# A change to a kernel

A Trainium2 kernel in Tile for eight cores. Each change is traced through the code before it is run; then its result is given, and at the end why.

## The inputs

From the reference program:

~~~python
kernel_name = 'mk_flamingo_gated_d1_seqx_r2_16b317'
~~~

The reference program's inputs, by name, type and shape, before any split over the cores:

~~~text
x: bfloat16 [16, 256, 1024]
ctx_1024: bfloat16 [16, 256, 512]
mask_Bx1x2048_ff1: bfloat16 [16, 1, 1024]
mask_Bx1x1024_ff1: bfloat16 [16, 1, 512]
g_xattn: bfloat16 [1]
g_ffn: bfloat16 [1]
L0_xattn_wq: bfloat16 [256, 256]
L0_xattn_bq: bfloat16 [256]
L0_xattn_wk: bfloat16 [256, 256]
L0_xattn_bk: bfloat16 [256]
L0_xattn_wv: bfloat16 [256, 256]
L0_xattn_bv: bfloat16 [256]
L0_xattn_wo: bfloat16 [256, 256]
L0_xattn_bo: bfloat16 [256]
L0_xattn_gamma: bfloat16 [256]
L0_xattn_beta: bfloat16 [256]
L0_ffn_w1: bfloat16 [1024, 1024]
L0_ffn_w3: bfloat16 [1024, 1024]
L0_ffn_w2: bfloat16 [1024, 1024]
L0_ffn_wr: bfloat16 [8, 1024]
~~~

## The kernel

This version passes the check below.

~~~python
import numpy as np
import ml_dtypes
import concourse.bass as bass
import concourse.tile as tile
from concourse import mybir
from concourse.libnrt import CoreAddress, get_dma_mask_from_physical, logical_to_physical_core_id
AF = mybir.ActivationFunctionType
ALU = mybir.AluOpType
AX = mybir.AxisListType
BF = mybir.dt.bfloat16
F32 = mybir.dt.float32
ENG = mybir.EngineType
EPS = 1e-5
CORES = ("core_a", "core_b", "hbm")
def input_shard_spec():
    return {
        "x": (CORES, None, None),
        "ctx_1024": (CORES, None, None),
        "mask_Bx1x2048_ff1": (CORES, None, None),
        "mask_Bx1x1024_ff1": (CORES, None, None),
        "L0_ffn_w1": (CORES, None),
        "L0_ffn_w3": (CORES, None),
        "L0_ffn_w2": (CORES, None),
    }
def _rank0_route(arm):
    lg = arm.logical
    base = lg - lg % 8
    phys = [logical_to_physical_core_id(base + q, arm.node_id_4) for q in range(8)]
    mine = get_dma_mask_from_physical(int(arm) % 128, phys[0])
    bits = {q: bin(get_dma_mask_from_physical(phys[q], phys[0])).count("1") for q in range(1, 8)}
    far = {q: int(n < 16) for q, n in bits.items()}
    tot = [sum(n for q, n in bits.items() if far[q] == f) for f in range(2)]
    ca = CoreAddress.from_physical(phys[0])
    return lg % 8, dict(pid=ca.pnc, routing_id=ca.rid, dma_engine_mask=mine), far, tot
def kernel(tc, ins, outs):
    nc = tc.nc
    out = outs[0]
    x, ctx = ins["x"], ins["ctx_1024"]
    mask, mcond = ins["mask_Bx1x2048_ff1"], ins["mask_Bx1x1024_ff1"]
    cen = (np.eye(256) - 1.0 / 256).reshape(2, 128, 256).transpose(1, 0, 2).reshape(128, 512)
    ident_d = nc.inline_tensor(np.eye(128).astype(ml_dtypes.bfloat16), name="identd")
    cen_d = nc.inline_tensor(cen.astype(ml_dtypes.bfloat16), name="cend")
    iota_d = nc.inline_tensor(np.tile(np.arange(8.0), (128, 1)).astype(np.float32), name="iotad")
    with (
        tc.tile_pool(name="per", bufs=1) as P,
        tc.tile_pool(name="wk", bufs=2) as K,
        tc.tile_pool(name="psm", bufs=2, space=bass.MemoryType.PSUM) as PSM,
        tc.tile_pool(name="psz", bufs=2, space=bass.MemoryType.PSUM) as PSZ,
        tc.tile_pool(name="psh", bufs=4, space=bass.MemoryType.PSUM) as PSH,
        tc.manual_schedule(),
    ):
        def pm(shape, dt, name):
            return PSM.tile(shape, dt, name=name, tag="m")
        def pz(shape, dt, name):
            return PSZ.tile(shape, dt, name=name, tag="z")
        def ph(shape, dt, name):
            return PSH.tile(shape, dt, name=name, tag="h")
        V, S, G_, T = nc.vector, nc.scalar, nc.gpsimd, nc.tensor
        S.preload_act_table_set("natural_log_exp_and_others")
        ctx_sb = P.tile([128, 2, 2, 512], BF, name="ctx_sb")
        x_sb = [P.tile([128, 2, 1024], BF, name=f"x_sb{b}", tag=f"xh{b}") for b in range(2)]
        wst = P.tile([128, 4, 2, 256], BF, name="wst")
        rows = P.tile([28, 128], BF, name="rows")
        mrow8 = P.tile([8, 128], BF, name="mrow8")
        ident_t = P.tile([128, 128], BF, name="ident_t")
        cen_t = P.tile([128, 512], BF, name="cen_t")
        iota_t = P.tile([128, 8], F32, name="iota_t")
        qkb = P.tile([128, 512], BF, name="qkb")
        maskr = P.tile([128, 2, 1024], BF, name="maskr")
        betar = P.tile([128, 256], BF, name="betar")
        gam = P.tile([128, 256], BF, name="gam")
        g2 = P.tile([128, 2], BF, name="g2")
        wnat = [K.tile([128, 1024], BF, name=f"wnat{i}", tag="wnat", bufs=2) for i in range(3)]
        wr_nat = P.tile([8, 1024], BF, name="wr_nat")
        ident = ident_t[:]
        cen_sb = cen_t[:].rearrange("p (c o) -> p c o", c=2)
        def wload(e, i, n):
            e.dma_start(out=wst[:, i], in_=ins["L0_xattn_" + n][:].rearrange("(oc p) c -> p oc c", p=128))
        def bload(e, dst, src):
            e.dma_start(out=dst, in_=src.rearrange("(cc p) t -> p cc t", p=128))
        def vload(e, dst, n):
            e.dma_start(out=dst, in_=ins["L0_xattn_" + n][:].rearrange("(a p) -> a p", p=128))
        wTs = [K.tile([128, 8, 128], BF, name=f"wTs{i}", tag="wTs", bufs=2) for i in range(3)]
        wTb = [P.tile([128, 8, 8, 128], BF, name=f"wTb{i}") for i in range(3)]
        recv = P.tile([128, 7, 2, 2, 2, 512], BF, name="recv")
        usend = P.tile([128, 2, 32], F32, name="usend")
        urecv = [P.tile([128, 8, 32], F32, name=f"urecv{h}") for h in range(2)]
        shared = [*[w[:] for w in wTb], recv[:], *[u[:] for u in urecv]]
        cm = tc.collective(replica_groups=[list(range(8))], shared_outs=shared, sems=13)
        cc_ = cm.__enter__()
        s_w, s_u, s_x = cc_.sems[0:3], cc_.sems[3:5], cc_.sems[5:13]
        zeros = P.tile([128, 512], BF, name="zeros")
        V.memset(zeros[:], 0.0)
        V.memset(qkb[:], 0.0)
        V.memset(betar[:], 0.0)
        V.memset(maskr[:], 0.0)
        wload(nc.sync, 0, "wq")
        wload(S, 1, "wk")
        nc.sync.dma_start(out=ident_t[:], in_=ident_d[:, :])
        S.dma_start(out=mrow8[:], in_=mcond[:].rearrange("b o (j p) -> (b o j) p", p=128))
        nc.sync.dma_start(out=wnat[0][:], in_=ins["L0_ffn_w1"][:, :])
        bload(nc.sync, ctx_sb[:, 0], ctx[0])
        G_.dma_start(out=g2[:, 0:1], in_=ins["g_xattn"][:].partition_broadcast(128))
        G_.dma_start(out=g2[:, 1:2], in_=ins["g_ffn"][:].partition_broadcast(128))
        G_.dma_start(out=qkb[0:1, 0:256], in_=ins["L0_xattn_bq"][:].unsqueeze(0))
        G_.dma_start(out=qkb[0:1, 256:512], in_=ins["L0_xattn_bk"][:].unsqueeze(0))
        G_.dma_start(out=betar[0:1, :], in_=ins["L0_xattn_beta"][:].unsqueeze(0))
        bload(nc.sync, x_sb[0][:], x[0])
        wload(nc.sync, 2, "wo")
        nc.sync.dma_start(out=cen_t[:], in_=cen_d[:, :])
        wload(nc.sync, 3, "wv")
        G_.dma_start(out=maskr[0:1], in_=mask[:].rearrange("b o t -> o b t"))
        G_.dma_start(out=gam[:], in_=ins["L0_xattn_gamma"][:].partition_broadcast(128))
        vload(G_, rows[0:2, :], "bv")
        vload(G_, rows[2:4, :], "bo")
        G_.dma_start(out=rows[4:20, :], in_=mask[:].rearrange("b o (j p) -> (b o j) p", p=128))
        bload(nc.sync, ctx_sb[:, 1], ctx[1])
        bload(nc.sync, x_sb[1][:], x[1])
        nc.sync.dma_start(out=wnat[1][:], in_=ins["L0_ffn_w3"][:, :])
        nc.sync.dma_start(out=wr_nat[:], in_=ins["L0_ffn_wr"][:, :])
        nc.sync.dma_start(out=iota_t[:], in_=iota_d[:, :])
        eps_t = P.tile([128, 1], F32, name="eps_t")
        V.memset(eps_t[:], EPS)
        nhalf = P.tile([128, 2], F32, name="nhalf")
        V.memset(nhalf[:], -0.5)
        none2 = P.tile([128, 2], F32, name="none2")
        V.memset(none2[:], -1.0)
        scr = P.tile([1, 4], F32, name="scr")
        ones = P.tile([128, 128], BF, name="ones")
        pb = [P.tile([128, 2, 128], BF, name=f"pb{b}") for b in range(2)]
        row0 = P.tile([128, 128], BF, name="row0")
        warm = ph([128, 512], F32, "warm")
        def fill(n):
            for _ in range(n):
                T.matmul(warm[:], lhsT=zeros[:, 0:128], rhs=zeros[:], start=True, stop=True)
        fill(9)
        wst6 = P.tile([128, 8, 6], F32, name="wst6")
        wmv = P.tile([128, 8, 2], F32, name="wmv")
        wrs = P.tile([128, 8], F32, name="wrs")
        wn = P.tile([128, 4, 2, 256], BF, name="wn")
        def rsqrt_act(dst, src, scale=1.0):
            S.activation(dst, src, AF.Ln, bias=eps_t[:], scale=scale)
            S.activation(dst, dst, AF.Exp, scale=-0.5)
        def wstats(i):
            for k in (2 * i, 2 * i + 1):
                V.bn_stats(wst6[:, k], wst[:, i, k % 2])
            for k in (2 * i, 2 * i + 1):
                V.bn_aggr(wmv[:, k], wst6[:, k])
        def wnorm(e, i):
            for k in (2 * i, 2 * i + 1):
                e.tensor_scalar(wn[:, i, k % 2], wst[:, i, k % 2], wmv[:, k, 0:1], wrs[:, k : k + 1], ALU.subtract, ALU.mult)
        wqkT = P.tile([128, 2, 512], BF, name="wqkT")
        woT = P.tile([128, 2, 256], BF, name="woT")
        mc = P.tile([128, 24], F32, name="mc")
        cols = P.tile([128, 4], BF, name="cols")
        wsum = P.tile([128, 1], F32, name="wsum")
        w1c = P.tile([128, 1024], BF, name="w1c")
        qk = [K.tile([128, 4, 512], BF, name=f"qk{b}", tag="qk", bufs=3) for b in range(2)]
        def qk_stage(b, j, e, pool=pm):
            q_ps = pool([128, 512], F32, "q_ps")
            for c in range(2):
                T.matmul(q_ps[:], lhsT=ctx_sb[:, b, c, j * 128 : j * 128 + 128], rhs=wqkT[:, c], start=(c == 0), stop=False)
            T.matmul(q_ps[:], lhsT=row0[:], rhs=qkb[:], start=False, stop=True)
            m = mc[:, b * 4 + j : b * 4 + j + 1]
            if e is S:
                S.activation(qk[b][:, j], q_ps[:], AF.Copy, scale=m)
            else:
                V.tensor_scalar(qk[b][:, j], q_ps[:], m, None, ALU.mult)
        def s_stage(b):
            s_ps = pm([128, 2, 32], F32, "s_ps")
            for g in range(2):
                for j in range(4):
                    for i in range(4):
                        h = g * 128 + i * 32
                        T.matmul(s_ps[32 * i : 32 * i + 32, g], lhsT=qk[b][:, j, h : h + 32], rhs=qk[b][:, j, 256 + h : 256 + h + 32], start=(j == 0), stop=(j == 3), tile_position=(0, 32 * i))
            return s_ps
        def s_exp(s_ps):
            mx = K.tile([128, 2], F32, name="mx")
            V.reduce_max(mx[:], s_ps[:], axis=AX.X)
            sm = K.tile([128, 2, 32], F32, name="sm")
            V.tensor_tensor(sm[:], s_ps[:], mx[:].unsqueeze(2).to_broadcast([128, 2, 32]), ALU.subtract)
            S.activation(sm[:], sm[:], AF.Exp, scale=1.0 / 90.0)
            return sm
        def s_fin(b, sm):
            se = K.tile([128, 2], F32, name="se")
            V.reduce_sum(se[:], sm[:], axis=AX.X)
            V.reciprocal(se[:], se[:])
            for i in range(4):
                sl = slice(32 * i, 32 * i + 32)
                V.tensor_tensor(pb[b][sl, :, 32 * i : 32 * i + 32], sm[sl], se[sl].unsqueeze(2).to_broadcast([32, 2, 32]), ALU.mult)
        xmv = [K.tile([128, 2, 2], F32, name=f"xmv{b}", tag="xmv") for b in range(2)]
        xr = [K.tile([128, 2], F32, name=f"xr{b}", tag="xr") for b in range(2)]
        xmu = [K.tile([128, 2, 2], BF, name=f"xmu{b}", tag="xmu") for b in range(2)]
        def xstat(b, c):
            xs6 = K.tile([128, 2, 6], F32, name="xs6")
            for h in range(2):
                V.bn_stats(xs6[:, h], x_sb[b][:, c, h * 512 : h * 512 + 512])
            V.bn_aggr(xmv[b][:, c], xs6[:])
        def xmean(b):
            G_.tensor_scalar(xmu[b][:, :, 0], xmv[b][:, :, 0], -1.0, None, ALU.mult)
            G_.tensor_tensor(xmu[b][:, :, 1], xmv[b][:, :, 0], xmu[b][:, :, 0], ALU.add)
            G_.tensor_scalar(xmu[b][:, :, 1], xmu[b][:, :, 1], -1.0, None, ALU.mult)
        def rsqrt_pool(dst, src, scale):
            G_.tensor_scalar(dst, src, scale, EPS, ALU.mult, ALU.add)
            G_.tensor_tensor(dst, dst, nhalf[:], ALU.pow)
        at = [K.tile([128, 2, 256], BF, name=f"at{b}", tag="at") for b in range(2)]
        mt = [K.tile([128, 2, 256], BF, name=f"mt{b}", tag="mt") for b in range(2)]
        brow = [K.tile([128, 256], BF, name=f"brow{b}", tag="brow") for b in range(2)]
        def a_stage(b):
            a_ps = pm([128, 2, 256], F32, "a_ps")
            for g in range(2):
                T.matmul(a_ps[:, g], lhsT=pb[b][:, g], rhs=woT[:, g], start=True, stop=True)
            if b == 0:
                S.copy(at[b][:], a_ps[:])
            else:
                S.copy(at[b][:], a_ps[:])
        def m_stage(b):
            m_ps = [pm([128, 256], F32, "m_ps") for c in range(2)]
            for c in range(2):
                for g in range(2):
                    T.matmul(m_ps[c][:], lhsT=wn[:, 3, g, c * 128 : c * 128 + 128], rhs=at[b][:, g], start=(g == 0), stop=False)
                T.matmul(m_ps[c][:], lhsT=ident, rhs=cen_sb[:, c], start=False, stop=True)
            V.tensor_scalar(mt[b][:, 0], m_ps[0][:], xr[b][:, 0:1], None, ALU.mult)
            S.activation(mt[b][:, 1], m_ps[1][:], AF.Copy, scale=xr[b][:, 1:2])
            b_ps = pz([1, 256], F32, "b_ps")
            for g in range(2):
                T.matmul(b_ps[:], lhsT=cols[:, g : g + 1], rhs=at[b][:, g], start=(g == 0), stop=False)
            for g in range(2):
                T.matmul(b_ps[:], lhsT=cols[:, 2 + g : 3 + g], rhs=cen_sb[:, g], start=False, stop=False)
            return b_ps
        def b_stage(b, b_ps):
            for g in range(2):
                for q in range(2):
                    T.matmul(b_ps[:], lhsT=xmu[b][:, g, q : q + 1], rhs=mt[b][:, g], start=False, stop=(g == 1 and q == 1))
            V.tensor_copy(brow[b][0:1, :], b_ps[:])
        xbT = [K.tile([128, 8, 256], BF, name=f"xbT{b}", tag="qk", bufs=3) for b in range(2)]
        xb_ps = {}
        def xb_mm(b, jj, pool):
            p = xb_ps[b, jj] = pool([128, 2, 256], F32, "xb_ps")
            for q in range(2):
                ts = slice((2 * jj + q) * 128, (2 * jj + q) * 128 + 128)
                for c in range(2):
                    T.matmul(p[:, q, c * 128 : c * 128 + 128], lhsT=x_sb[b][:, c, ts], rhs=ident, start=(q == 0 and c == 0), stop=False)
        def xb_bias(b, jj):
            for q in range(2):
                ts = slice((2 * jj + q) * 128, (2 * jj + q) * 128 + 128)
                T.matmul(xb_ps[b, jj][:, q], lhsT=maskr[:, b, ts], rhs=betar[:], start=False, stop=(q == 1))
        def xb_evac(b, jj, e):
            (S.copy if e is S else V.tensor_copy)(xbT[b][:, 2 * jj : 2 * jj + 2], xb_ps.pop((b, jj))[:])
        xT = P.tile([128, 2, 8, 256], BF, name="xT")
        z_ps = {}
        def z_mm(b, jj):
            p = pz([128, 2, 256], F32, "z_ps")
            z_ps[b, jj] = p
            for q in range(2):
                ts = slice((2 * jj + q) * 128, (2 * jj + q) * 128 + 128)
                for c in range(2):
                    T.matmul(p[:, q], lhsT=x_sb[b][:, c, ts], rhs=mt[b][:, c], start=(q == 0 and c == 0), stop=False)
        def z_bias(b, jj):
            T.matmul(z_ps[b, jj][:], lhsT=row0[:], rhs=brow[b][:].unsqueeze(1).to_broadcast([128, 2, 256]), start=False, stop=True)
        def z_sq(b, jj, act):
            p = z_ps[b, jj]
            ss = K.tile([128, 2], F32, name="ss")
            for q in range(2):
                junk = K.tile([128, 256], BF, name="junk")
                S.activation(junk[:], p[:, q], AF.Square, accum_out=ss[:, q : q + 1])
            rm = K.tile([128, 2], F32, name="rm")
            if act:
                rsqrt_act(rm[:], ss[:], scale=1.0 / 256)
            else:
                rsqrt_pool(rm[:], ss[:], 1.0 / 256)
            return rm
        def z_y(b, jj, rm, e):
            p = z_ps.pop((b, jj))
            V.tensor_tensor(rm[:], rm[:], mc[:, 8 + b * 8 + 2 * jj : 10 + b * 8 + 2 * jj], ALU.mult)
            y = K.tile([128, 2, 256], BF, name="y")
            for q in range(2):
                V.scalar_tensor_tensor(y[:, q], p[:, q], rm[:, q : q + 1], gbc[:], ALU.mult, ALU.mult)
                if e is G_:
                    G_.tensor_tensor(xT[:, b, 2 * jj + q], y[:, q], xbT[b][:, 2 * jj + q], ALU.add)
            if e is V:
                V.tensor_tensor(xT[:, b, 2 * jj : 2 * jj + 2], y[:], xbT[b][:, 2 * jj : 2 * jj + 2], ALU.add)
        def z_post(b, jj, act, e):
            z_y(b, jj, z_sq(b, jj, act), e)
        x1 = P.tile([128, 2, 2, 2, 512], BF, name="x1")
        n6 = [K.tile([128, 2, 2, 6], F32, name=f"n6{b}", tag="n6") for b in range(2)]
        nmv = [K.tile([128, 2, 2], F32, name=f"nmv{b}", tag="nmv") for b in range(2)]
        rr = [K.tile([128, 2], F32, name=f"rr{b}", tag="rr") for b in range(2)]
        def nat(b, th, e):
            p = pm([128, 2, 4, 128], BF, "n_ps")
            for c in range(2):
                for q in range(4):
                    T.transpose(p[:, c, q], xT[:, b, 4 * th + q, c * 128 : c * 128 + 128], ident)
            (S.copy if e is S else V.tensor_copy)(x1[:, b, th].rearrange("p c (q t) -> p c q t", q=4), p[:])
        def nat_bn(b, th):
            for c in range(2):
                V.bn_stats(n6[b][:, c, th], x1[:, b, th, c])
        def nat_rs(b):
            for c in range(2):
                V.bn_aggr(nmv[b][:, c], n6[b][:, c])
            rsqrt_pool(rr[b][:], nmv[b][:, :, 1], 1.0)
        h1 = [K.tile([128, 2, 1024], BF, name=f"h1_{b}", tag="h1") for b in range(2)]
        h2 = [P.tile([128, 2, 1024], BF, name=f"h2{b}", tag=f"xh{b}") for b in range(2)]
        G = P.tile([128, 4, 8], BF, name="G")
        wrT = P.tile([128, 8, 8], BF, name="wrT")
        wrs_bc = P.tile([128, 8], F32, name="wrs_bc")
        def wr_stage():
            p = pm([128, 8, 8], BF, "wr_ps")
            for k in range(8):
                T.transpose(p[:, k], wr_nat[:, k * 128 : k * 128 + 128], ident[0:8, 0:8])
            V.tensor_copy(wrT[:], p[:])
            p = pm([128, 8], F32, "wrs_ps")
            for k in range(8):
                T.matmul(p[:], lhsT=ones[:], rhs=wrT[:, k], start=(k == 0), stop=(k == 7))
            V.tensor_copy(wrs_bc[:], p[:])
        def gate(b):
            lg_ps = pm([128, 2, 8], F32, "lg_ps")
            for t in range(2):
                for k in range(8):
                    T.matmul(lg_ps[:, t], lhsT=xT[:, b, k, t * 128 : t * 128 + 128], rhs=wrT[:, k], start=(k == 0), stop=(k == 7))
            lgs = K.tile([128, 2, 8], F32, name="lgs")
            mx8 = K.tile([128, 2, 8], F32, name="mx8")
            ix8 = K.tile([128, 2, 8], mybir.dt.uint32, name="ix8")
            for t in range(2):
                V.tensor_scalar(lgs[:, t], wrs_bc[:], nmv[b][:, t, 0:1], None, ALU.mult)
            V.tensor_tensor(lgs[:], lg_ps[:], lgs[:], ALU.subtract)
            for t in range(2):
                V.max(mx8[:, t], lgs[:, t])
            for t in range(2):
                V.max_index(ix8[:, t], mx8[:, t], lgs[:, t])
            gt = K.tile([128, 2], F32, name="gt")
            V.tensor_tensor(gt[:], mx8[:, :, 0], mx8[:, :, 1], ALU.subtract)
            V.tensor_tensor(gt[:], gt[:], rr[b][:], ALU.mult)
            S.activation(gt[:], gt[:], AF.Tanh, scale=0.5)
            ixf = K.tile([128, 2, 2], F32, name="ixf")
            V.tensor_copy(ixf[:], ix8[:, :, 0:2])
            gg = K.tile([128, 2, 2], F32, name="gg")
            V.tensor_scalar(gg[:, 0], gt[:], 0.5, 0.5, ALU.mult, ALU.add)
            V.tensor_scalar(gg[:, 1], gt[:], -0.5, 0.5, ALU.mult, ALU.add)
            oh = K.tile([128, 2, 2, 8], F32, name="oh")
            for t in range(2):
                for q in range(2):
                    V.tensor_scalar(oh[:, q, t], iota_t[:], ixf[:, t, q : q + 1], gg[:, q, t : t + 1], ALU.is_equal, ALU.mult)
            V.tensor_tensor(G[:, 2 * b : 2 * b + 2], oh[:, 0], oh[:, 1], ALU.add)
        g1 = {}
        def g1_mm(b, t, half, ks):
            if ks[0] == 0:
                g1[b, t, half] = ph([128, 4, 128], F32, "g1_ps")
            p = g1[b, t, half]
            for k in ks:
                T.matmul(p[:], lhsT=xT[:, b, k, t * 128 : t * 128 + 128], rhs=wTb[0][:, half * 4 : half * 4 + 4, k], start=(k == 0), stop=(k == 7))
        def g1_silu(b, t, half):
            p = g1.pop((b, t, half))
            S.activation(h1[b][:, t, half * 512 : half * 512 + 512], p[:], AF.Silu, scale=rr[b][:, t : t + 1])
        hT = {}
        def h_T(b, t, pool):
            p = pool([128, 8, 128], BF, "hT_ps")
            for k in range(8):
                T.transpose(p[:, k], h1[b][:, t, k * 128 : k * 128 + 128], ident)
            hT[b, t] = K.tile([128, 8, 128], BF, name="hT")
            for q in range(2):
                V.tensor_copy(hT[b, t][:, 4 * q : 4 * q + 4], p[:, 4 * q : 4 * q + 4])
        def gemm2(b, t, half, mid=None):
            p = ph([128, 4, 128], F32, "g2_ps")
            for k in range(8):
                if k == 4 and mid is not None:
                    mid()
                T.matmul(p[:], lhsT=hT[b, t][:, k], rhs=wTb[1][:, half * 4 : half * 4 + 4, k], start=(k == 0), stop=(k == 7))
            S.activation(h2[b][:, t, half * 512 : half * 512 + 512], p[:], AF.Silu)
        winc = [0, 0, 0]
        def w_tr(i, src, e, pool):
            t_ps = pool([128, 8, 128], BF, "t_ps")
            for k in range(8):
                T.transpose(t_ps[:, k], src[:, k * 128 : k * 128 + 128], ident)
            e(wTs[i][:], t_ps[:])
            winc[i] = cc_.remote_dma_broadcast_einops(wTb[i][:], wTs[i][:], remote_sem=s_w[i], repeat="R p k d -> S p R k d")
        def w_wait(i):
            cc_.wait_inc(s_w[i], winc[i], acquire=[wTb[i][:]])
        def send_x1(b, th):
            for arm in tc.SwitchCoreId([ENG.Pool], n=128):
                r, route, far, tot = _rank0_route(arm)
                if r == 0:
                    G_.memset(scr[0:1, 0:1], 0.0)
                else:
                    cc_.remote_dma(recv[:, r - 1, b, th], x1[:, b, th], remote_sem=s_x[b * 4 + th * 2 + far[r]], **route)
            for arm in tc.SwitchCoreId([ENG.Pool], n=128):
                r, route, far, tot = _rank0_route(arm)
                if r == 0:
                    for f in range(2):
                        if tot[f]:
                            cc_.wait_inc(s_x[b * 4 + th * 2 + f], tot[f], acquire=[recv[:, q - 1, b, th] for q in range(1, 8) if far[q] == f])
                else:
                    G_.memset(scr[0:1, 1:2], 0.0)
        u_ps = {}
        def u_mm(half, t):
            if t == 0:
                u_ps[half] = pm([128, 4, 8], F32, "u_ps")
                T.matmul(u_ps[half][:], lhsT=zeros[0:1, 0:128], rhs=zeros[0:1, 0:32], start=True, stop=False)
            for kk in range(4):
                T.matmul(u_ps[half][:, kk], lhsT=h2[t // 2][:, t % 2, half * 512 + kk * 128 : half * 512 + kk * 128 + 128], rhs=G[:, t], start=False, stop=(t == 3 and kk == 3))
        def u_send(half):
            V.tensor_copy(usend[:, half], u_ps[half][:].rearrange("p k e -> p (k e)"))
            inc = cc_.remote_dma_broadcast_einops(urecv[half][:], usend[:, half], remote_sem=s_u[half], repeat="R p k -> S p R k")
            cc_.wait_inc(s_u[half], inc, acquire=[urecv[half][:]])
        wstats(0)
        rsqrt_act(wrs[:, 0:2], wmv[:, 0:2, 1])
        wstats(1)
        rsqrt_act(wrs[:, 2:4], wmv[:, 2:4, 1])
        S.activation(w1c[:], wnat[0][:], AF.Copy, scale=1.0 / 1024, accum_out=wsum[:])
        wqk_ps = [pm([128, 512], BF, "wqk_ps") for cc in range(2)]
        for i in range(2):
            wnorm(V, i)
            for oc in range(2):
                for cc in range(2):
                    T.transpose(wqk_ps[cc][:, i * 256 + oc * 128 : i * 256 + oc * 128 + 128], wn[:, i, oc, cc * 128 : cc * 128 + 128], ident)
        m8_ps = pz([128, 8], BF, "m8_ps")
        T.transpose(m8_ps[:], mrow8[:], ident[0:8, 0:8])
        fill(1)
        V.memset(row0[:], 0.0)
        V.memset(row0[0:1, :], 1.0)
        V.tensor_copy(wqkT[:, 0], wqk_ps[0][:])
        S.copy(wqkT[:, 1], wqk_ps[1][:])
        V.tensor_copy(mc[:, 0:8], m8_ps[:])
        V.tensor_scalar(w1c[:], wnat[0][:], wsum[:], None, ALU.subtract)
        th = P.tile([128, 2], F32, name="th")
        G_.tensor_scalar(th[:], g2[:], 2.0, 60.0, ALU.mult, ALU.min)
        qk_stage(0, 0, S)
        S.activation(th[:], th[:], AF.Exp)
        G_.tensor_scalar(th[:], th[:], 1.0, None, ALU.add)
        G_.tensor_tensor(th[:], th[:], none2[:], ALU.pow)
        G_.tensor_scalar(th[:], th[:], -2.0, 1.0, ALU.mult, ALU.add)
        G_.tensor_scalar(betar[0:1, :], betar[0:1, :], th[0:1, 0:1], None, ALU.mult)
        qk_stage(0, 1, S)
        xstat(0, 0)
        qk_stage(0, 2, S, pz)
        qk_stage(0, 3, S, pz)
        gbc = P.tile([128, 256], BF, name="gbc")
        G_.tensor_scalar(gbc[:], gam[:], th[:, 0:1], None, ALU.mult)
        wstats(2)
        wstats(3)
        V.memset(pb[0][:], 0.0)
        fill(1)
        s_ps = s_stage(0)
        rsqrt_act(wrs[:, 4:8], wmv[:, 4:8, 1])
        sm = s_exp(s_ps)
        w_tr(0, w1c, S.copy, ph)
        xb_mm(0, 0, ph)
        xb_mm(0, 1, ph)
        xb_mm(0, 2, ph)
        wnorm(V, 2)
        wnorm(G_, 3)
        s_fin(0, sm)
        woc_ps = pm([128, 2, 256], F32, "woc_ps")
        for dc in range(2):
            for oc in range(2):
                T.matmul(woc_ps[:, dc], lhsT=wn[:, 2, oc, dc * 128 : dc * 128 + 128], rhs=cen_sb[:, oc], start=(oc == 0), stop=(oc == 1))
        S.copy(woT[:], woc_ps[:])
        xb_bias(0, 0)
        xb_bias(0, 1)
        xb_bias(0, 2)
        G_.dma_start(out=wnat[2][:], in_=ins["L0_ffn_w2"][:, :])
        x1r = P.tile([128, 256], BF, name="x1r")
        G_.memset(x1r[:], 0.0)
        xstat(0, 1)
        a_stage(0)
        rsqrt_act(xr[0][:], xmv[0][:, :, 1])
        xmean(0)
        cols_ps = pm([128, 20], BF, "cols_ps")
        T.transpose(cols_ps[:], rows[0:20, :], ident[0:20, 0:20])
        V.tensor_copy(cols[:], cols_ps[:, 0:4])
        V.tensor_copy(mc[:, 8:24], cols_ps[:, 4:20])
        V.memset(brow[0][:], 0.0)
        V.memset(brow[1][:], 0.0)
        V.memset(pb[1][:], 0.0)
        V.memset(ones[:], 1.0)
        qk_stage(1, 0, S, pz)
        b_ps = m_stage(0)
        xb_evac(0, 0, S)
        xb_mm(0, 3, ph)
        xb_bias(0, 3)
        fill(1)
        b_stage(0, b_ps)
        z_mm(0, 0)
        z_mm(0, 1)
        z_bias(0, 0)
        z_bias(0, 1)
        rm = z_sq(0, 0, True)
        qk_stage(1, 1, V)
        w_tr(1, wnat[1], V.tensor_copy, pm)
        rm1 = z_sq(0, 1, True)
        qk_stage(1, 2, S)
        z_y(0, 0, rm, V)
        z_mm(0, 2)
        z_bias(0, 2)
        xb_evac(0, 1, S)
        qk_stage(1, 3, S)
        z_y(0, 1, rm1, G_)
        xb_evac(0, 2, S)
        rm = z_sq(0, 2, True)
        xb_evac(0, 3, S)
        w_wait(0)
        g1_mm(0, 0, 0, [0, 1])
        g1_mm(0, 0, 1, [0, 1])
        s_ps = s_stage(1)
        sm = s_exp(s_ps)
        z_mm(0, 3)
        z_bias(0, 3)
        z_y(0, 2, rm, G_)
        rm = z_sq(0, 3, True)
        s_fin(1, sm)
        g1_mm(0, 0, 0, [2, 3])
        g1_mm(0, 0, 1, [2, 3])
        a_stage(1)
        S.preload_act_table_set("silu_and_others")
        xstat(1, 0)
        z_y(0, 3, rm, V)
        xb_mm(1, 0, pz)
        xb_bias(1, 0)
        xb_evac(1, 0, S)
        nat(0, 0, S)
        send_x1(0, 0)
        xstat(1, 1)
        rsqrt_pool(xr[1][:], xmv[1][:, :, 1], 1.0)
        xmean(1)
        g1_mm(0, 0, 0, [4, 5])
        g1_mm(0, 0, 1, [4, 5])
        b_ps = m_stage(1)
        nat_bn(0, 0)
        g1_mm(0, 0, 0, [6, 7])
        g1_mm(0, 0, 1, [6, 7])
        nat(0, 1, S)
        nat_bn(0, 1)
        nat_rs(0)
        send_x1(0, 1)
        b_stage(1, b_ps)
        for j in range(4):
            nc.sync.dma_start(out=x1r[32 * j : 32 * j + 8, :], in_=x1[0:8, 0, j // 2, 0, 256 * (j % 2) : 256 * (j % 2) + 256])
        g1_mm(0, 1, 0, list(range(8)))
        z_mm(1, 0)
        z_bias(1, 0)
        rm = z_sq(1, 0, False)
        g1_silu(0, 0, 0)
        g1_silu(0, 0, 1)
        xb_mm(1, 1, pz)
        xb_bias(1, 1)
        xb_evac(1, 1, S)
        wr_stage()
        g1_mm(0, 1, 1, list(range(8)))
        z_y(1, 0, rm, V)
        w_wait(1)
        h_T(0, 0, ph)
        z_mm(1, 1)
        z_bias(1, 1)
        g1_silu(0, 1, 0)
        rm1 = z_sq(1, 1, False)
        g1_silu(0, 1, 1)
        xb_mm(1, 2, pm)
        xb_bias(1, 2)
        xb_evac(1, 2, V)
        gemm2(0, 0, 0)
        z_y(1, 1, rm1, V)
        h_T(0, 1, ph)
        z_mm(1, 2)
        z_bias(1, 2)
        rm = z_sq(1, 2, False)
        xb_mm(1, 3, pm)
        xb_bias(1, 3)
        xb_evac(1, 3, V)
        gemm2(0, 0, 1)
        w_tr(2, wnat[2], V.tensor_copy, pm)
        z_y(1, 2, rm, V)
        z_mm(1, 3)
        z_bias(1, 3)
        rm = z_sq(1, 3, False)
        nat(1, 0, S)
        nat_bn(1, 0)
        send_x1(1, 0)
        gemm2(0, 1, 0)
        z_y(1, 3, rm, V)
        gate(0)
        gemm2(0, 1, 1)
        nat(1, 1, S)
        nat_bn(1, 1)
        nat_rs(1)
        send_x1(1, 1)
        g1_mm(1, 0, 0, list(range(8)))
        g1_silu(1, 0, 0)
        g1_mm(1, 0, 1, list(range(8)))
        w_wait(2)
        g1_silu(1, 0, 1)
        g1_mm(1, 1, 0, list(range(8)))
        h_T(1, 0, pz)
        gate(1)
        g1_silu(1, 1, 0)
        g1_mm(1, 1, 1, list(range(8)))
        g1_silu(1, 1, 1)
        gemm2(1, 0, 0)
        h_T(1, 1, pz)
        gemm2(1, 0, 1)
        ub = P.tile([128, 2, 32], BF, name="ub")
        f_ps = pz([128, 256], F32, "f_ps")
        T.matmul(f_ps[:], lhsT=zeros[0:1, 0:128], rhs=zeros[0:1, 0:256], start=True, stop=False)
        def f_stage(half):
            with nc.allow_low_precision("bf16 operand of the last matmul"):
                V.reduce_sum(ub[:, half], urecv[half][:].rearrange("p r k -> p k r"), axis=AX.X)
            for kk in range(4):
                k = half * 4 + kk
                for j in range(4):
                    T.matmul(f_ps[32 * j : 32 * j + 8, :], lhsT=ub[:, half, kk * 8 : kk * 8 + 8], rhs=wTb[2][:, 2 * j : 2 * j + 2, k], start=False, stop=(k == 7), tile_position=(0, 32 * j))
        for t in range(3):
            u_mm(0, t)
        gemm2(1, 1, 0)
        for t in range(3):
            u_mm(1, t)
        def half0():
            u_mm(0, 3)
            u_send(0)
        gemm2(1, 1, 1, half0)
        u_mm(1, 3)
        u_send(1)
        f_stage(0)
        f_stage(1)
        cm.__exit__(None, None, None)
        fin = P.tile([128, 256], BF, name="fin")
        V.scalar_tensor_tensor(fin[:], f_ps[:], th[:, 1:2], x1r[:], ALU.mult, ALU.add)
        for arm in tc.SwitchCoreId([ENG.SP], n=128):
            if arm.logical % 8 == 0:
                far = _rank0_route(arm)[2]
                for b in range(2):
                    for th_ in range(2):
                        ts = slice(th_ * 512, th_ * 512 + 512)
                        for c in range(2):
                            lo = 8 if (b == 0 and c == 0) else 0
                            nc.sync.dma_start(out=out[b, c * 128 + lo : c * 128 + 128, ts], in_=x1[lo:128, b, th_, c])
                        for r in sorted(range(1, 8), key=lambda q: far[q]):
                            nc.sync.dma_start(out=out[2 * r + b][:, ts].rearrange("(c p) t -> p c t", p=128), in_=recv[:, r - 1, b, th_])
                for j in range(4):
                    nc.sync.dma_start(out=out[0, 0:8, 256 * j : 256 * j + 256], in_=fin[32 * j : 32 * j + 8, :])
~~~

## The check

Each version is built for the chip and then run in the instruction-level simulator with its race detector on. The run must end, and the outputs must be finite and agree with the reference within bounds. A version can fail by a data race, a semaphore race, a deadlock, NaN or inf, wrong values, a read of memory that it has not written, or a refusal by the build. The simulator fills memory that was never written with NaN and refuses most reads of bytes that still belong to an earlier tile. Tile gives a tile its slot at its first write; tiles of one tag take their slots in the order in which the code first writes them, while other ready work may be reordered; a deadlock over slots is found when the kernel is built.

## Change 1, to the kernel above

~~~diff
--- before.py
+++ after.py
@@ -100,10 +100,10 @@
         S.dma_start(out=mrow8[:], in_=mcond[:].rearrange("b o (j p) -> (b o j) p", p=128))
         nc.sync.dma_start(out=wnat[0][:], in_=ins["L0_ffn_w1"][:, :])
         bload(nc.sync, ctx_sb[:, 0], ctx[0])
+        G_.dma_start(out=qkb[0:1, 0:256], in_=ins["L0_xattn_bq"][:].unsqueeze(0))
+        G_.dma_start(out=qkb[0:1, 256:512], in_=ins["L0_xattn_bk"][:].unsqueeze(0))
         G_.dma_start(out=g2[:, 0:1], in_=ins["g_xattn"][:].partition_broadcast(128))
         G_.dma_start(out=g2[:, 1:2], in_=ins["g_ffn"][:].partition_broadcast(128))
-        G_.dma_start(out=qkb[0:1, 0:256], in_=ins["L0_xattn_bq"][:].unsqueeze(0))
-        G_.dma_start(out=qkb[0:1, 256:512], in_=ins["L0_xattn_bk"][:].unsqueeze(0))
         G_.dma_start(out=betar[0:1, :], in_=ins["L0_xattn_beta"][:].unsqueeze(0))
         bload(nc.sync, x_sb[0][:], x[0])
         wload(nc.sync, 2, "wo")
@@ -368,11 +368,13 @@
                 T.matmul(p[:], lhsT=hT[b, t][:, k], rhs=wTb[1][:, half * 4 : half * 4 + 4, k], start=(k == 0), stop=(k == 7))
             S.activation(h2[b][:, t, half * 512 : half * 512 + 512], p[:], AF.Silu)
         winc = [0, 0, 0]
-        def w_tr(i, src, e, pool):
-            t_ps = pool([128, 8, 128], BF, "t_ps")
+        w_ps = {}
+        def w_T(i, src, pool):
+            w_ps[i] = pool([128, 8, 128], BF, "t_ps")
             for k in range(8):
-                T.transpose(t_ps[:, k], src[:, k * 128 : k * 128 + 128], ident)
-            e(wTs[i][:], t_ps[:])
+                T.transpose(w_ps[i][:, k], src[:, k * 128 : k * 128 + 128], ident)
+        def w_send(i, e):
+            (S.copy if e is S else V.tensor_copy)(wTs[i][:], w_ps.pop(i)[:])
             winc[i] = cc_.remote_dma_broadcast_einops(wTb[i][:], wTs[i][:], remote_sem=s_w[i], repeat="R p k d -> S p R k d")
         def w_wait(i):
             cc_.wait_inc(s_w[i], winc[i], acquire=[wTb[i][:]])
@@ -425,133 +427,131 @@
         th = P.tile([128, 2], F32, name="th")
         G_.tensor_scalar(th[:], g2[:], 2.0, 60.0, ALU.mult, ALU.min)
         qk_stage(0, 0, S)
+        qk_stage(0, 1, S)
         S.activation(th[:], th[:], AF.Exp)
         G_.tensor_scalar(th[:], th[:], 1.0, None, ALU.add)
         G_.tensor_tensor(th[:], th[:], none2[:], ALU.pow)
         G_.tensor_scalar(th[:], th[:], -2.0, 1.0, ALU.mult, ALU.add)
         G_.tensor_scalar(betar[0:1, :], betar[0:1, :], th[0:1, 0:1], None, ALU.mult)
-        qk_stage(0, 1, S)
         xstat(0, 0)
         qk_stage(0, 2, S, pz)
-        qk_stage(0, 3, S, pz)
         gbc = P.tile([128, 256], BF, name="gbc")
         G_.tensor_scalar(gbc[:], gam[:], th[:, 0:1], None, ALU.mult)
         wstats(2)
+        qk_stage(0, 3, S, pz)
+        rsqrt_act(wrs[:, 4:6], wmv[:, 4:6, 1])
+        V.memset(pb[0][:], 0.0)
         wstats(3)
-        V.memset(pb[0][:], 0.0)
-        fill(1)
+        wnorm(V, 2)
         s_ps = s_stage(0)
-        rsqrt_act(wrs[:, 4:8], wmv[:, 4:8, 1])
+        rsqrt_act(wrs[:, 6:8], wmv[:, 6:8, 1])
         sm = s_exp(s_ps)
-        w_tr(0, w1c, S.copy, ph)
-        xb_mm(0, 0, ph)
-        xb_mm(0, 1, ph)
-        xb_mm(0, 2, ph)
-        wnorm(V, 2)
-        wnorm(G_, 3)
-        s_fin(0, sm)
+        wnorm(V, 3)
+        w_T(0, w1c, pz)
         woc_ps = pm([128, 2, 256], F32, "woc_ps")
         for dc in range(2):
             for oc in range(2):
                 T.matmul(woc_ps[:, dc], lhsT=wn[:, 2, oc, dc * 128 : dc * 128 + 128], rhs=cen_sb[:, oc], start=(oc == 0), stop=(oc == 1))
         S.copy(woT[:], woc_ps[:])
+        s_fin(0, sm)
+        xb_mm(0, 0, ph)
         xb_bias(0, 0)
+        xb_mm(0, 1, ph)
         xb_bias(0, 1)
-        xb_bias(0, 2)
+        w_send(0, S)
         G_.dma_start(out=wnat[2][:], in_=ins["L0_ffn_w2"][:, :])
         x1r = P.tile([128, 256], BF, name="x1r")
         G_.memset(x1r[:], 0.0)
         xstat(0, 1)
         a_stage(0)
-        rsqrt_act(xr[0][:], xmv[0][:, :, 1])
-        xmean(0)
         cols_ps = pm([128, 20], BF, "cols_ps")
         T.transpose(cols_ps[:], rows[0:20, :], ident[0:20, 0:20])
         V.tensor_copy(cols[:], cols_ps[:, 0:4])
         V.tensor_copy(mc[:, 8:24], cols_ps[:, 4:20])
-        V.memset(brow[0][:], 0.0)
+        rsqrt_act(xr[0][:], xmv[0][:, :, 1])
+        xmean(0)
+        xb_mm(0, 2, ph)
+        xb_bias(0, 2)
+        b_ps = m_stage(0)
+        xb_evac(0, 0, S)
+        xb_evac(0, 1, V)
+        b_stage(0, b_ps)
         V.memset(brow[1][:], 0.0)
         V.memset(pb[1][:], 0.0)
-        V.memset(ones[:], 1.0)
-        qk_stage(1, 0, S, pz)
-        b_ps = m_stage(0)
-        xb_evac(0, 0, S)
         xb_mm(0, 3, ph)
         xb_bias(0, 3)
-        fill(1)
-        b_stage(0, b_ps)
         z_mm(0, 0)
+        z_bias(0, 0)
         z_mm(0, 1)
-        z_bias(0, 0)
         z_bias(0, 1)
+        xb_evac(0, 2, S)
+        xstat(1, 0)
         rm = z_sq(0, 0, True)
+        qk_stage(1, 0, S)
+        rm1 = z_sq(0, 1, True)
+        z_y(0, 0, rm, V)
+        z_y(0, 1, rm1, V)
+        xb_evac(0, 3, S)
         qk_stage(1, 1, V)
-        w_tr(1, wnat[1], V.tensor_copy, pm)
-        rm1 = z_sq(0, 1, True)
-        qk_stage(1, 2, S)
-        z_y(0, 0, rm, V)
+        w_T(1, wnat[1], ph)
+        w_send(1, S)
         z_mm(0, 2)
         z_bias(0, 2)
-        xb_evac(0, 1, S)
-        qk_stage(1, 3, S)
-        z_y(0, 1, rm1, G_)
-        xb_evac(0, 2, S)
+        qk_stage(1, 2, S)
         rm = z_sq(0, 2, True)
-        xb_evac(0, 3, S)
         w_wait(0)
         g1_mm(0, 0, 0, [0, 1])
         g1_mm(0, 0, 1, [0, 1])
-        s_ps = s_stage(1)
-        sm = s_exp(s_ps)
         z_mm(0, 3)
         z_bias(0, 3)
-        z_y(0, 2, rm, G_)
-        rm = z_sq(0, 3, True)
-        s_fin(1, sm)
+        rm1 = z_sq(0, 3, True)
+        qk_stage(1, 3, S)
+        z_y(0, 2, rm, V)
         g1_mm(0, 0, 0, [2, 3])
         g1_mm(0, 0, 1, [2, 3])
+        z_y(0, 3, rm1, V)
+        s_ps = s_stage(1)
+        nat(0, 0, S)
+        sm = s_exp(s_ps)
+        S.preload_act_table_set("silu_and_others")
+        nat_bn(0, 0)
+        s_fin(1, sm)
+        g1_mm(0, 0, 0, [4, 5])
+        g1_mm(0, 0, 1, [4, 5])
+        send_x1(0, 0)
+        nat(0, 1, S)
+        g1_mm(0, 0, 0, [6, 7])
+        g1_mm(0, 0, 1, [6, 7])
+        nat_bn(0, 1)
+        nat_rs(0)
+        send_x1(0, 1)
         a_stage(1)
-        S.preload_act_table_set("silu_and_others")
-        xstat(1, 0)
-        z_y(0, 3, rm, V)
+        xstat(1, 1)
+        rsqrt_pool(xr[1][:], xmv[1][:, :, 1], 1.0)
+        xmean(1)
         xb_mm(1, 0, pz)
         xb_bias(1, 0)
         xb_evac(1, 0, S)
-        nat(0, 0, S)
-        send_x1(0, 0)
-        xstat(1, 1)
-        rsqrt_pool(xr[1][:], xmv[1][:, :, 1], 1.0)
-        xmean(1)
-        g1_mm(0, 0, 0, [4, 5])
-        g1_mm(0, 0, 1, [4, 5])
+        g1_mm(0, 1, 0, list(range(8)))
         b_ps = m_stage(1)
-        nat_bn(0, 0)
-        g1_mm(0, 0, 0, [6, 7])
-        g1_mm(0, 0, 1, [6, 7])
-        nat(0, 1, S)
-        nat_bn(0, 1)
-        nat_rs(0)
-        send_x1(0, 1)
-        b_stage(1, b_ps)
         for j in range(4):
             nc.sync.dma_start(out=x1r[32 * j : 32 * j + 8, :], in_=x1[0:8, 0, j // 2, 0, 256 * (j % 2) : 256 * (j % 2) + 256])
-        g1_mm(0, 1, 0, list(range(8)))
+        b_stage(1, b_ps)
+        xb_mm(1, 1, pz)
+        xb_bias(1, 1)
+        xb_evac(1, 1, S)
+        g1_silu(0, 0, 0)
+        g1_silu(0, 0, 1)
         z_mm(1, 0)
         z_bias(1, 0)
         rm = z_sq(1, 0, False)
-        g1_silu(0, 0, 0)
-        g1_silu(0, 0, 1)
-        xb_mm(1, 1, pz)
-        xb_bias(1, 1)
-        xb_evac(1, 1, S)
-        wr_stage()
         g1_mm(0, 1, 1, list(range(8)))
+        w_wait(1)
         z_y(1, 0, rm, V)
-        w_wait(1)
-        h_T(0, 0, ph)
+        h_T(0, 0, pm)
+        g1_silu(0, 1, 0)
         z_mm(1, 1)
         z_bias(1, 1)
-        g1_silu(0, 1, 0)
         rm1 = z_sq(1, 1, False)
         g1_silu(0, 1, 1)
         xb_mm(1, 2, pm)
@@ -567,16 +567,19 @@
         xb_bias(1, 3)
         xb_evac(1, 3, V)
         gemm2(0, 0, 1)
-        w_tr(2, wnat[2], V.tensor_copy, pm)
+        w_T(2, wnat[2], pm)
         z_y(1, 2, rm, V)
         z_mm(1, 3)
         z_bias(1, 3)
         rm = z_sq(1, 3, False)
+        w_send(2, V)
         nat(1, 0, S)
         nat_bn(1, 0)
         send_x1(1, 0)
         gemm2(0, 1, 0)
         z_y(1, 3, rm, V)
+        V.memset(ones[:], 1.0)
+        wr_stage()
         gate(0)
         gemm2(0, 1, 1)
         nat(1, 1, S)
@@ -634,5 +637,5 @@
                             nc.sync.dma_start(out=out[b, c * 128 + lo : c * 128 + 128, ts], in_=x1[lo:128, b, th_, c])
                         for r in sorted(range(1, 8), key=lambda q: far[q]):
                             nc.sync.dma_start(out=out[2 * r + b][:, ts].rearrange("(c p) t -> p c t", p=128), in_=recv[:, r - 1, b, th_])
-                for j in range(4):
-                    nc.sync.dma_start(out=out[0, 0:8, 256 * j : 256 * j + 256], in_=fin[32 * j : 32 * j + 8, :])
+        for j in range(4):
+            (nc.sync, S)[j % 2].dma_start(out=out[0, 0:8, 256 * j : 256 * j + 256], in_=fin[32 * j : 32 * j + 8, :])
~~~

### Trace

1. The diff, hunk by hunk.
   - Loads: the two `qkb` row DMAs move ahead of the `g2` DMAs on the Pool queue.
   - `w_tr` splits into `w_T` (eight transposes into a PSUM tile held in `w_ps`) and `w_send` (copy to `wTs[i]`, then the broadcast).
   - Front section: `wrs[:, 4:8]` becomes two halves; `wnorm(V, 3)` replaces `wnorm(G_, 3)`; weight 0 uses tag z; two `fill(1)` calls go.
   - Batch 0: `m_stage(0)`, `b_stage(0)` and the xb evacuations move; `V.memset(brow[0][:], 0.0)` is a minus line; `ones` is set later; `qk_stage(1, *)` moves to tag m.
   - Middle: `w_T(1)` uses tag h; both `z_y` calls for jj=1,2 move from Pool to Vector; `s_stage(1)`, `nat(0, *)` and `a_stage(1)` are reordered; `h_T(0, 0)` uses tag m.
   - Late: `w_T(2)`/`w_send(2, V)` split; `wr_stage()` follows the memset of `ones`.
   - Tail: the four `fin` stores leave the rank-0 arm and alternate between SP and ACT.

2. Loads. `qkb` is cleared by `V.memset(qkb[:], 0.0)` before either DMA; Tile orders that overlap by access history. The destinations of the moved DMAs are disjoint from `g2`. This closes.

3. The split of `w_tr`. Can `w_send` run before its PSUM tile exists? The pairs are `w_T(0, w1c, pz)` then `w_send(0, S)`; `w_T(1, wnat[1], ph)` then `w_send(1, S)`; `w_T(2, wnat[2], pm)` then `w_send(2, V)`. Each tile is 8 x 128 x 2 = 2048 bytes, one bank. `winc[i]` is set in `w_send(i)`, and each `w_wait(i)` comes after it: `w_wait(0)` after `qk_stage(1, 2, S)`, `w_wait(1)` after `z_sq(1, 0, False)`, `w_wait(2)` near `g1_mm(1, 0, 1, ...)`. One increment source per `s_w[i]`, as before.

4. Slots of tag z (2). Order: m8, q(0,2), q(0,3), w0, b_ps, z(0,0), z(0,1). w0 needs q(0,2), copied by ScalarE earlier. b_ps takes the slot of q(0,3). z(0,0) needs w0, released by `w_send(0, S)`, which precedes it. z(0,1) needs b_ps, released by `V.tensor_copy(brow[b][0:1, :], b_ps[:])`. Then z(0,2) and z(0,3) follow `z_y(0, 0, rm, V)` and `z_y(0, 1, rm1, V)`. For batch 1: xb(1,0), b_ps, xb(1,1), z(1,0), z(1,1); each predecessor is evacuated by an earlier line. No cycle.

5. Slots of tag h (4). Order: warm, xb(0,0), xb(0,1), xb(0,2), xb(0,3), w1, g1(0,0,0), g1(0,0,1), g1(0,1,0), g1(0,1,1). xb(0,3) takes warm, whose last use is now the fill before `V.memset(row0[:], 0.0)`. w1 takes xb(0,0), evacuated before. g1(0,1,1) takes w1, released by `w_send(1, S)`. gemm2(0,0,0) takes g1(0,0,0), already drained by `g1_silu(0, 0, 0)`. No cycle.

6. Slots of tag m (2). A middle trip: q(1,0), q(1,1), q(1,2), q(1,3), s_ps, n_ps(0,0), n_ps(0,1), a_ps, then two m_ps. n_ps(0,1) waits for s_ps, whose last reader is the subtract inside `s_exp`, issued before it. Late: h_T(0,0), xb(1,2), xb(1,3), w2, n_ps(1,0); `w_send(2, V)` stands before `nat(1, 0, S)`, and n_ps needs only xb(1,3). The wr tiles follow with earlier tiles drained. No cycle.

7. SBUF tag qk (3 slots). First writes now run qk[0], xbT[0], qk[1], xbT[1]. xbT[1] needs qk[0]'s slot, last read in `s_stage(0)`, long before. Both shapes are 4096 bytes. This closes.

8. The removed memset. Who writes all 128 partitions of `brow[0]`? The old line was `V.memset(brow[0][:], 0.0)`. The new code keeps only `V.memset(brow[1][:], 0.0)`, after `b_stage(0, b_ps)`. A search of the plus lines finds memsets of `pb[0]` and `ones`, none of `brow[0]`. The one remaining writer is `V.tensor_copy(brow[b][0:1, :], b_ps[:])`, which fills partition 0 alone.

9. The reader. `z_bias(0, 0)` runs `T.matmul(z_ps[b, jj][:], lhsT=row0[:], rhs=brow[b][:].unsqueeze(1).to_broadcast([128, 2, 256]), ...)`. The moving operand covers partitions 0 to 127, 256 columns. Partitions 1 to 127 have never been written. Could `row0` mask them? `row0` is one on partition 0 and zero elsewhere, but the Trainium skill describes a matmul as `lhsT.T @ rhs`: every partition enters the sum, and 0 x NaN is NaN. So the read happens in full.

10. Could the bytes belong to an earlier tile? Tag brow has two slots and only `brow[0]` and `brow[1]` use them, so `brow[0]` gets a fresh slot at its first write, the one-row copy. The bytes are the NaN fill. Left alone, NaN would enter `z_ps`, `ss`, `xT` and `x1`; the faulty read itself comes first, at jj=0. Batch 1 is covered by its memset.

11. The remaining places. `wnorm(V, 3)` reads `wrs[:, 6:8]` after its own rsqrt. `xstat(1, 0)` and `xstat(1, 1)` both precede the use of `xmv[1]`. `wr_stage()` reads `ones` after its memset and before `gate(0)`. `z_y` for jj=1 reads xbT rows evacuated by `xb_evac(0, 1, V)`.

12. The tail. All eight cores now store `out[0, 0:8]`. Whether `out` is one tensor per core is not in the printed lines; rank 0's other stores start at row 8, so they do not overlap. This comes at the very end in any case.

13. Weighing. No slot cycle or illegal operand shows, so the build is expected to finish. The first certain fault, on every schedule, is the matmul in `z_bias(0, 0)` reading partitions 1 to 127 of `brow[0]`, unwritten since its memset went. The forecast is a read of memory never written; the same fault reported by its NaN would be E.

Verdict before the run: it reads memory that it has not written, or goes out of bounds (chance of passing: 3 in 100).

### Result

The version read memory that it had not written, or went out of bounds.

~~~text
concourse.bass_interp.WorkerFailure: Worker process crashed during simulation: 1 (exit code 1), 3 (exit code 1), 5 (exit code 1), 7 (exit code 1), 8 (exit code 1)
Worker 1 raised RuntimeError: Attempt to read data for sbuf tensor brow0_216 (id: 65) accessed memory that's partially uninitialized
(The other workers' errors are in this exception's `raised`, and on stderr.)
~~~

## Trying a fix

Steps 8 to 10 found this fault. Worker 1's message names brow0_216 (id: 65), the `brow[0]` whose memset step 8 misses; its "partially uninitialized" is step 9's read of partitions 1 to 127. The repair must clear the whole tile before `b_stage(0, b_ps)` copies its row.

~~~diff
--- before.py
+++ after.py
@@ -469,4 +469,5 @@
         V.tensor_copy(cols[:], cols_ps[:, 0:4])
         V.tensor_copy(mc[:, 8:24], cols_ps[:, 4:20])
+        V.memset(brow[0][:], 0.0)
         rsqrt_act(xr[0][:], xmv[0][:, :, 1])
         xmean(0)
~~~

The memset writes all 128 partitions of `brow[0]` before the copy of row 0, so `z_bias(0, 0)` reads zeros below that row. It adds no tile, slot or cross-engine cycle; `brow[1]` keeps its own memset. The main risk is a second fault hidden so far: all eight cores now store `fin` to `out[0, 0:8]`, which would race if `out` were shared. The reordered slots showed no cycle, so a pass is likelier. Chance of passing: 84 in 100.

The patched version passed the check.

The run confirms that the one line cures the fault, and the version so patched passed; it was not run on a chip. Of the change only the dropped memset of `brow[0]` is taken back; every other line stays. "must clear the whole tile" is too strong: a matmul over partition 0 alone, with `row0[0:1, :]` and `brow[b][0:1, :]`, would also avoid the read. The moved loads, slot orders and `fin` stores passed together, and no run tested any of them alone.

## Why change 1 failed

The deciding rule, that a matmul reads every partition its operands name whatever the stationary row holds, and that such a read of unwritten bytes, as in `z_bias(0, 0)`, is refused, comes from the code, the check and the message. In the first passing kernel the full-height memset of `brow[0]` protected these lines.

On a chip `row0` supplies zero weights for partitions 1 to 127, so finite leftovers would add nothing, while leftover NaN or Inf bits would spoil `z_ps`. What those bytes would hold is open, and this was not run.

The trace in hindsight. The forecast before the first run was right. Step 8 decided it by searching the plus lines for a writer of `brow[0]`; steps 9 and 10 carried it to the matmul.

Step 1, "`qk_stage(1, *)` moves to tag m": only `qk_stage(1, 0, S, pz)` changed tag; the other three already used the default `pm`.

Step 3, "One increment source per `s_w[i]`": one line of code raises it, but all eight cores run that line, so eight senders add to each receiver's count.

Step 12, "rank 0's other stores start at row 8": `lo` is 8 only for `b == 0 and c == 0`, otherwise 0; `out[0, 0:8]` is still not touched.

Step 12's doubt about all cores storing `fin` rested on unseen lines; the patched version keeps those stores and passed in the simulator. It also carries the slot orders of steps 4 to 7.

To carry over. When a change drops a memset of a tile whose other writers fill only part of it, list every reader that goes beyond the part they write; a zero stationary row in a matmul does not stop the read of the unwritten partitions.
